# A change to a kernel

A Trainium2 kernel in raw Bass. Each change is traced through the code before it is run; then its result is given, and at the end why.

## The inputs

From the reference program:

~~~python
kernel_name = 'mk_decoder_preln_d1_seqx_r8_6cd3f8'
~~~

The reference program's inputs, by name, type and shape:

~~~text
x: float32 [8, 128, 256]
ctx_2048: float32 [8, 128, 256]
L0_attn_Wq: float32 [256, 256]
L0_attn_bq: float32 [256]
L0_attn_Wk: float32 [256, 64]
L0_attn_bk: float32 [64]
L0_attn_Wv: float32 [256, 64]
L0_attn_bv: float32 [64]
L0_attn_Wo: float32 [256, 256]
L0_attn_bo: float32 [256]
L0_ffn_gate_w: float32 [16, 256]
L0_ffn_sgate_w: float32 [1, 256]
L0_ffn_w13: float32 [16, 352, 256]
L0_ffn_w2: float32 [16, 256, 176]
L0_ffn_shared_gate_up_w: float32 [1408, 256]
L0_ffn_shared_down_w: float32 [256, 704]
~~~

## The kernel

This version passes the check below. Parts that the changes do not touch are left out, as marked.

~~~python
from contextlib import ExitStack
import numpy as np
import concourse.bass as bass
from concourse import mybir
F32 = mybir.dt.float32
F32R = mybir.dt.float32r
BF16 = mybir.dt.bfloat16
U32 = mybir.dt.uint32
U16 = mybir.dt.uint16
I32 = mybir.dt.int32
ALU = mybir.AluOpType
ACT = mybir.ActivationFunctionType
AX = mybir.AxisListType
B, T, D = 8, 128, 256
NH, DH, NG = 16, 16, 4
PAD = 32
BLK = 4
TILES = 4
STK = 64
KC = D // 128
QKV = NH * DH + 2 * NG * DH
ROT = NH * DH + NG * DH
TOPK = 4
NE, HE, HS = 16, 176, 704
SC = -(-HS // 128)
NCO = NE + 1
NG2 = NCO + 1
HALF = 512
NHALF = B * T // HALF
HB = B // NHALF
WROW = KC * 256 + D
GU = 2 * HE
REGION = B * T
ROWS = 64
NBLK = -(-((B * T * TOPK + NE * (ROWS - 1)) // ROWS) // 2)
RW = 3
RB = 4
PACK = 6
WORDS = -(-NBLK // PACK)
NEXP = WORDS * PACK
EMPTY = NE * REGION
PICKS = B * T * TOPK
YROW = PICKS + NBLK * 128
UNPLACED = float(2 ** 16)
XW = D + 2 * TOPK
NZERO = 3
LOT = 4
SCALE = DH ** -0.5
EPS = 1e-5
MASKED = -1e30
LATER = (slice(2, 4), slice(4, B))
WARM = (13, 3, 22, 3)
def decoder_layer(nc, x_in, ctx_in, ctxt_in, wqkv_in, bqkv_in, wo_in, bo_in, rope_in, masks_in, gate_in,
                  w13_in, w2_in, shared_in, ident_in, iota_in, tri_in, upto_in, picks_in, dump_in, packs_in, out):
    ctx = ExitStack()
    with ctx:
        def sb(name, shape, dt=F32):
            return ctx.enter_context(nc.sbuf_tensor(name, shape, dt))
        def bank(name, dt=F32):
            return ctx.enter_context(nc.psum_tensor(name, [128, 2048 // mybir.dt.size(dt)], dt))
        def sem(name):
            return ctx.enter_context(nc.semaphore(name))
        base = -(-nc.sbuf_base // 32) * 32
        cursor = [base]
        def place(name, shape, dt=F32):
            n = 1
            for extent in shape[1:]:
                n *= extent
            at = cursor[0]
            cursor[0] = at + -(-n * mybir.dt.size(dt) // 32) * 32
            return nc.alloc_sbuf_tensor_at(name, shape, dt, offset=at)
# ... lines 72 to 119 left out
        after = place("after", [NE, 2, 2 * NEXP])
# ... lines 121 to 188 left out
        cursor[0] = cross_at
        xb = place("xb", [128, RB, XW])
        w2 = place("w2", [128, NE, KC, D])
        xbt = place("xbt", [128, 2, KC, 128])
        sg = place("sg", [128, 2, HE])
        hb = place("hb", [128, 2, D])
        hbt = place("hbt", [128, 2, KC, 128])
        yb = place("yb", [128, RB, D])
        cursor[0] = max(cursor[0], after_cross)
        sb("slab", [128, (cursor[0] - base) // 4])
        x_slots = nc.dram_tensor("x_slots", [EMPTY + 128, XW], F32)
        y_picks = nc.dram_tensor("y_picks", [YROW, D], F32)
        keys_d = nc.dram_tensor("keys_d", [B, 2, 3, DH, 2 * BLK * 128], F32)
# ... lines 202 to 207 left out
        LOTS = (slice(0, LOT), slice(LOT, B - 1), slice(B - 1, B))
        LOGITS_AT, RANKS_AT, COUNTS_AT, TABLE_AT = (0, 0, 256), (128, 128, 296), 0, 16
        ps_r = [ps_x, ps_w, ps_w]
        def logits_of(i):
            n = LOTS[i].stop - LOTS[i].start
            return ps_r[i][:, LOGITS_AT[i]:LOGITS_AT[i] + NG2 * n].rearrange("p (b e) -> p b e", e=NG2)
        def ranks_of(i):
            n = LOTS[i].stop - LOTS[i].start
            return ps_r[i][:, RANKS_AT[i]:RANKS_AT[i] + NE * n].rearrange("p (b e) -> p b e", e=NE)
# ... lines 217 to 314 left out
        rows_added = sem("rows_added")
        xb_loaded = [sem(f"xb_loaded{r}") for r in range(RB)]
        w2_loaded = sem("w2_loaded")
        w2_odd_loaded = [sem(f"w2_odd_loaded{r}") for r in range(RW)]
        w13_odd_ready = sem("w13_odd_ready")
        yb_placed = [sem(f"yb_placed{r}") for r in range(RB)]
        hb_padded = sem("hb_padded")
        xbt_psum = sem("xbt_psum")
# ... lines 323 to 334 left out
        SELF, CROSS = 0, 1
        @block.sync
        def _(sp):
# ... lines 338 to 350 left out
            def store_keys(part, source):
                for half in range(2):
                    sp.dma_start(keys_d[:, half, part, :, :].rearrange("c d (q m) -> (d q) c m", q=BLK),
                                 source[64 * half:64 * half + 64, :, :].bitcast(F32)).then_inc(keys_stored, 16)
            def load_keys(c):
                if c:
                    sp.wait_ge(scores_psum[CROSS], 4 * c)
                for half in range(2):
                    sp.dma_start(ktc[STK * half:STK * half + 3 * DH, :, :, :].bitcast(F32).rearrange("p u j n -> p (u j n)"),
                                 keys_d[c, half].rearrange("s d m -> (s d) m")).then_inc(ktc_loaded, 16)
# ... lines 361 to 385 left out
            def load_down(n):
                if n >= RW:
                    sp.wait_ge(yb_psum, n - RW + 1)
                e = sp.value_load(table[0:1, n:n + 1], min_val=0, max_val=NE - 1)
                sp.dma_start(w2_odd[:, n % RW, :, :].rearrange("p k d -> p (k d)"),
                             w2_in[:, bass.ds(e, 1), :, :].rearrange("p e k d -> p (e k d)")).then_inc(w2_odd_loaded[n % RW], 16)
# ... lines 392 to 396 left out
            for n in range(NBLK):
                load_down(n)
            for r in range(RB):
                sp.wait_ge(yb_placed[r], 16 * len(range(r, NBLK, RB)))
            for b in range(B):
                sp.dma_start(yg[:, b, :, :], y_picks[T * TOPK * b:T * TOPK * (b + 1), :].rearrange("(p k) d -> p k d", k=TOPK)
# ... lines 403 to 408 left out
        def _(pool):
# ... lines 410 to 445 left out
            def inverse_deviation(kind, b):
                pool.wait_ge(ve_ready[kind], b + 1)
                pool.tensor_tensor(rstd2[:, kind:kind + 1], ve2[:, kind:kind + 1], expo[:, 0:1], ALU.pow
                                   ).then_inc(rstd_ready[kind], 1)
            def pad_context(c):
                if not isinstance(c, int) or c:
                    pool.wait_ge(values_psum[CROSS], 2 * c)
                pool.tensor_copy(c_pad[:, :, :, 0:DH],
                                 ctx_sb[:, bass.ds(c, 1), :].rearrange("p b (j g d) -> p (b j) g d", j=BLK, g=TILES)
                                 ).then_inc(c_pad_ready, 1)
            def split_shared(c):
                pool.wait_ge(sw_loaded, 16 * c + 16)
                pool.tensor_copy(sw_h[:, bass.ds(c, 1), :].rearrange("p c n -> p (c n)"), sw_raw[:, :]).then_inc(swh_ready, 1)
                pool.wait_ge(swh_ready, c + 1)
                pool.tensor_tensor(sw_l[:, bass.ds(c, 1), :].rearrange("p c n -> p (c n)"), sw_raw[:, :],
                                   sw_h[:, bass.ds(c, 1), :].rearrange("p c n -> p (c n)").bitcast(F32), ALU.subtract
                                   ).then_inc(swl_ready, 1)
            def keep_rows(b):
                pool.wait_ge(xn3_ready, b + 1)
                pool.tensor_copy(x[:, bass.ds(b, 1), 0:D].rearrange("p b d -> p (b d)"), xn3[:, :]).then_inc(xn3_kept, 1)
            def scatter(b):
                for k in range(TOPK):
                    pool.indirect_dma_start(x_slots[:, :], bass.IndirectOffsetOnAxis(slots[:, TOPK * b + k:TOPK * b + k + 1], 0),
                                            x[:, b, :], None).then_inc(scattered, 16)
            def iteration(t, cross_on, tail_on):
                if cross_on:
                    pad_context(t - 1)
                turn(t + 1)
                if tail_on:
                    inverse_deviation(CROSS, t - 2)
                    keep_rows(t - 2)
                    pool.wait_ge(qk_low, 2 * t + 4)
                    split_shared(t - 2)
                else:
                    pool.wait_ge(var1_ready, 2 + t)
                    pool.tensor_tensor(rstd1[:, LATER[t]], ve1[:, LATER[t]], expo[:, LATER[t]], ALU.pow
                                       ).then_inc(rstd1_ready, 1)
                inverse_deviation(SELF, t)
            iteration(0, False, False)
            iteration(1, True, False)
            with pool.Fori(2, B - 1) as t:
                iteration(t, True, True)
            pad_context(B - 2)
            pool.wait_ge(rows_zeroed, 16 * (NE + 1))
            pool.wait_ge(gate_loaded, 96)
            pool.wait_ge(xn3_kept, LOT)
            pool.wait_ge(slots_ready, 1)
            scatter(0)
            inverse_deviation(CROSS, B - 3)
            keep_rows(B - 3)
            split_shared(SC - 1)
            inverse_deviation(SELF, B - 1)
            scatter(1)
            pad_context(B - 1)
            inverse_deviation(CROSS, B - 2)
            keep_rows(B - 2)
            scatter(2)
            scatter(3)
            pool.wait_ge(xn3_kept, B - 1)
            pool.wait_ge(slots_ready, 2)
            scatter(4)
            inverse_deviation(CROSS, B - 1)
            keep_rows(B - 1)
            scatter(5)
            scatter(6)
            pool.wait_ge(xn3_kept, B)
            pool.wait_ge(slots_ready, 3)
            scatter(7)
            def place_rows(n):
                pool.wait_ge(yb_ready, n + 1)
                pool.wait_ge(ids_ready, n + 1)
                pool.indirect_dma_start(y_picks[:, :], bass.IndirectOffsetOnAxis(ids[:, n:n + 1], 0),
                                        yb[:, n % RB, :], None).then_inc(yb_placed[n % RB], 16)
            def gather_rows(n):
                if n >= RB:
                    pool.wait_ge(xbt_psum, n - RB + 1)
                    pool.wait_ge(ids_ready, n - RB + 1)
                pool.indirect_dma_start(xb[:, n % RB, :], None, x_slots[:, :],
                                        bass.IndirectOffsetOnAxis(rows[:, n:n + 1], 0)).then_inc(xb_loaded[n % RB], 16)
            pool.wait_ge(x3_ready, B)
            pool.wait_ge(table_ready, 1)
            pool.wait_ge(scattered, 16 * TOPK * B)
            for n in range(RB):
                gather_rows(n)
            for n in range(NBLK):
                if n + RB < NBLK:
                    gather_rows(n + RB)
                if n:
                    place_rows(n - 1)
            place_rows(NBLK - 1)
        @block.scalar
        def _(act):
            act.dma_start(ident[:, :], ident_in).then_inc(ident_loaded, 16)
            act.dma_start(bqkv[:, :], bqkv_in.partition_broadcast(128)).then_inc(rope_loaded, 16)
            act.dma_start(masks[:, :, :].bitcast(U16), masks_in).then_inc(masks_loaded, 16)
            act.dma_start(bo[:, :], bo_in.partition_broadcast(128)).then_inc(wo_loaded, 16)
            act.dma_start(wo[:, :, :], wo_in.rearrange("(k p) n -> p k n", p=128)).then_inc(wo_loaded, 16)
            def front_a(f):
                act.wait_ge(xt1_psum, f + 1)
                act.activation(xt1[:, :, :], ps_w[:, 0:KC * 128].rearrange("p (k n) -> p k n", k=KC), ACT.Copy
                               ).then_inc(xt1_ready, 1)
            def front_c(f, u):
                act.wait_ge(q_psum, 2 * f + u + 1)
                act.activation(qt[:, u, :, :], ps_q[:, :].rearrange("p (j n) -> p j n", j=BLK), ACT.Copy, scale=SCALE
                               ).then_inc(qt_ready, 1)
            def cross_q(c, u):
                act.wait_ge(qc_psum, 2 * c + u + 1)
                act.activation(qtc[:, u, :, :], ps_q[:, :].rearrange("p (j n) -> p j n", j=BLK), ACT.Copy, scale=SCALE
                               ).then_inc(qtc_ready, 1)
            def exps(kind, b, g):
                act.wait_ge(max_ready[kind], 4 * b + g + 1)
                for j in range(BLK):
                    ins = act.activation(probs[:, g, j, :], ps_s[g][:, 128 * j:128 * j + 128], ACT.Exp,
                                         bias=neg_max[:, g, j:j + 1])
                ins.then_inc(probs_ready[kind], 1)
            def take_probs_t(kind, b, g):
                act.wait_ge(probs_t_psum[kind], 4 * b + g + 1)
                act.activation(probs_t[:, g, :, :], ps_s[g].rearrange("p (j n) -> p j n", j=BLK), ACT.Copy
                               ).then_inc(probs_t_ready[kind][g // 2], 1)
            def take_values(kind, b):
                act.wait_ge(values_psum[kind], 2 * b + 2)
                act.activation((values_t if kind == SELF else values_tc)[:, :, :],
                               ps_o[:, :].rearrange("p (j n) -> p j n", j=BLK), ACT.Copy).then_inc(values_taken[kind], 1)
            def take_attn_t(b):
                act.wait_ge(attn_t_psum, b + 1)
                act.activation(attn_t[:, :, :], ps_x[:, 0:KC * 128].rearrange("p (k n) -> p k n", k=KC), ACT.Copy
                               ).then_inc(attn_t_ready, 1)
            def take_xth(b, source):
                act.wait_ge(xt3_psum, b + 1)
                act.activation(xth[:, :, bass.ds(b * T, T)],
                               source[:, 0:KC * 128].rearrange("p (k n) -> p k n", k=KC), ACT.Copy
                               ).then_inc(xth_ready, 1)
            def route_exps(i):
                bs = LOTS[i]
                act.wait_ge(shifted_ready, i + 1)
                act.activation(ex[:, bs, :], ex[:, bs, :], ACT.Exp).then_inc(exps_ready, 1)
                act.activation(ex_g[:, bs], logits_of(i)[:, :, NE], ACT.Exp, scale=-1.0).then_inc(exps_ready, 1)
            def iteration(t, cross_on, tail_on, lot=None):
                last = isinstance(t, int) and t == B - 1
                if tail_on:
                    take_values(CROSS, t - 2)
                if not last:
                    front_a(t + 1)
                for g in range(TILES):
                    exps(SELF, t, g)
                if lot is not None:
                    route_exps(lot)
                if cross_on:
                    cross_q(t - 1, 0)
                take_probs_t(SELF, t, 2)
                take_probs_t(SELF, t, 3)
                if cross_on:
                    cross_q(t - 1, 1)
                    exps(CROSS, t - 1, 0)
                take_values(SELF, t)
                if cross_on:
                    exps(CROSS, t - 1, 1)
                if tail_on:
                    take_xth(t - 2, ps_x)
                if cross_on:
                    exps(CROSS, t - 1, 2)
                    exps(CROSS, t - 1, 3)
                take_attn_t(t)
                if cross_on:
# ... lines 610 to 625 left out
            def gate(n):
                act.wait_ge(up_psum, 2 * n + 1)
                if n >= 2:
                    act.wait_ge(hid_ready, n - 1)
                act.activation(silu[:, n % 2, :], ps_g[n % 2][:, :], ACT.Silu).then_inc(silu_ready, 1)
            def high_hidden(n):
                act.wait_ge(hid_ready, n + 1)
                if n >= 2:
                    act.wait_ge(down_done, n - 1)
                act.activation(hid_h[:, n % 2, :], hid[:, n % 2, :], ACT.Copy).then_inc(hidh_ready, 1)
            def take_y(half):
                act.wait_ge(down_done, (half + 1) * SC)
                act.activation(y_t[:, 0, :], ps_y[0][:, :], ACT.Copy).then_inc(yt_ready, 1)
            take_values(CROSS, B - 2)
            for u in range(2):
                cross_q(B - 1, u)
            exps(CROSS, B - 1, 0)
            exps(CROSS, B - 1, 1)
            take_xth(B - 2, ps_x)
            exps(CROSS, B - 1, 2)
            exps(CROSS, B - 1, 3)
            route_exps(1)
            take_probs_t(CROSS, B - 1, 1)
            take_probs_t(CROSS, B - 1, 2)
            gate(0)
            take_values(CROSS, B - 1)
            high_hidden(0)
            gate(1)
            high_hidden(1)
            take_xth(B - 1, ps_w)
            gate(2)
            high_hidden(2)
            gate(3)
            route_exps(2)
            for n in range(3, SC):
                high_hidden(n)
                if n + 1 < SC:
                    gate(n + 1)
            take_y(0)
            def take_rows_t(n):
                act.wait_ge(xbt_psum, n + 1)
                if n >= 2:
                    act.wait_ge(gu_psum, n - 1)
                act.activation(xbt[:, n % 2, :, :], ps_xt[n % 2][:, 0:KC * 128].rearrange("p (k n) -> p k n", k=KC),
                               ACT.Copy).then_inc(xbt_ready, 1)
            def block_gate(n):
                act.wait_ge(gu_psum, n + 1)
                if n >= 2:
                    act.wait_ge(hb_ready, n - 1)
                act.activation(sg[:, n % 2, :], ps_gu[n % 2][:, 0:HE], ACT.Silu).then_inc(sg_ready, 1)
            def take_hidden_t(n):
                act.wait_ge(hbt_psum, n + 1)
                if n >= 2:
                    act.wait_ge(yb_psum, n - 1)
                act.activation(hbt[:, n % 2, :, :], ps_ht[n % 2][:, 0:KC * 128].rearrange("p (k n) -> p k n", k=KC),
                               ACT.Copy).then_inc(hbt_ready, 1)
            act.wait_ge(table_ready, 2)
            packed = [act.value_load(words[0:1, WORDS + i:WORDS + i + 1], min_val=0, max_val=NE ** PACK - 1) for i in range(WORDS)]
            number = act.alloc_register("expert_odd")
            def copy_up(n):
                act.reg_alu(number, packed[n // PACK], 4 * (n % PACK), ALU.logical_shift_right)
                act.reg_alu(number, number, NE - 1, ALU.bitwise_and)
                e = act.snap(number, min_val=0, max_val=NE - 1)
                if n >= 2:
                    act.wait_ge(gu_psum, n - 1)
                act.activation(w13_odd[:, n % 2, :, :], w13[:, bass.ds(e, 1), :, :].rearrange("p e k n -> p (e k) n"), ACT.Copy
                               ).then_inc(w13_odd_ready, 1)
            act.wait_ge(w13_loaded, 64)
            act.wait_ge(x2_ready, B)
            copy_up(0)
            copy_up(1)
            take_rows_t(0)
            take_rows_t(1)
            block_gate(0)
            copy_up(2)
            for n in range(NBLK):
                if n + 1 < NBLK:
                    block_gate(n + 1)
                take_hidden_t(n)
                if n + 2 < NBLK:
                    take_rows_t(n + 2)
                if n + 3 < NBLK:
                    copy_up(n + 3)
            gate(SC)
            for n in range(SC, 2 * SC):
                high_hidden(n)
                if n + 1 < 2 * SC:
                    gate(n + 1)
            take_y(1)
        @block.vector
        def _(dve):
            def one(ap, i):
                return ap[:, bass.ds(i, 1), :].rearrange("p b d -> p (b d)")
            links = [0]
            def link(ins):
                links[0] += 1
                ins.then_inc(chain1, 1)
                dve.wait_ge(chain1, links[0])
            def first_norms(bs):
                done = bs.start
                for b in range(bs.start, bs.stop):
                    dve.bn_stats(stat1[:, b, :], x[:, b, 0:D]).then_inc(stats1_ready, 1)
                for b in range(bs.start, bs.stop):
                    dve.wait_ge(stats1_ready, done + b + 1)
                    dve.bn_aggr(mv1[:, b, :], stat1[:, b, :]).then_inc(stats1_ready, 1)
                dve.wait_ge(stats1_ready, 2 * bs.stop)
                dve.tensor_scalar(ve1[:, bs], mv1[:, bs, 1], EPS, None, ALU.add).then_inc(var1_ready, 1)
            def front_n(f):
                if not isinstance(f, int) or f:
                    dve.wait_ge(xt1_psum, f)
                dve.tensor_scalar(xn1[:, :], one(x[:, :, 0:D], f), mv1[:, bass.ds(f, 1), 0], rstd1[:, bass.ds(f, 1)], ALU.subtract, ALU.mult).then_inc(xn1_ready, 1)
            def front_r(f):
                dve.wait_ge(qkv_psum, f + 1)
                dve.tensor_tensor(qkv[:, :], ps_w[:, 0:QKV], bqkv[:, :], ALU.add).then_inc(qkv_ready, 1)
            def stacks():
                nq = NH * DH
                return (qk[:, 0:nq].rearrange("p (h d) -> p h d", h=NH), qk[:, nq:ROT].rearrange("p (h d) -> p h d", h=NG),
                        q_stk[:, :, :].rearrange("p h (s d) -> p h s d", d=DH),
                        k_stk[:, :, :].rearrange("p h (s d) -> p h s d", d=DH))
            def front_p(f):
                queries, keys, q_parts, k_parts = stacks()
                dve.wait_ge(qk_ready, f + 1)
                dve.tensor_copy(q_parts[:, :, 0:2, :], queries.unsqueeze(2).broadcast_to([128, NH, 2, DH])
                                ).then_inc(qk_high, 1)
                dve.tensor_copy(k_parts[:, :, 0:3:2, :], keys.unsqueeze(2).broadcast_to([128, NG, 2, DH])
                                ).then_inc(qk_high, 1)
            def front_l(f):
                queries, keys, q_parts, k_parts = stacks()
                dve.wait_ge(qk_high, 2 * f + 2)
                dve.tensor_tensor(q_parts[:, :, 2, :], queries, q_parts[:, :, 0, :].bitcast(F32), ALU.subtract
                                  ).then_inc(qk_low, 1)
                dve.tensor_tensor(k_parts[:, :, 1, :], keys, k_parts[:, :, 0, :].bitcast(F32), ALU.subtract
                                  ).then_inc(qk_low, 1)
            def front_v(f):
                if not isinstance(f, int) or f:
                    dve.wait_ge(values_psum[SELF], 2 * f)
                dve.tensor_copy(v_pad[:, :, 0:DH], qkv[:, ROT:QKV].rearrange("p (g d) -> p g d", g=NG)
                                ).then_inc(v_ready, 1)
            def front_k(f):
                dve.wait_ge(k_psum, f + 1)
                dve.tensor_copy(kt[:, :, :], ps_w[:, 0:256].rearrange("p (u n) -> p u n", u=2)).then_inc(kt_ready, 1)
            def row_max(kind, b, g):
                dve.wait_ge(scores_psum[kind], 4 * b + g + 1)
                dve.tensor_reduce(neg_max[:, g, :], ps_s[g].rearrange("p (j n) -> p j n", j=BLK), AX.X, ALU.max,
                                  negate=True).then_inc(max_ready[kind], 1)
            def take_probs_t(kind, b, g):
                dve.wait_ge(probs_t_psum[kind], 4 * b + g + 1)
                dve.tensor_copy(probs_t[:, g, :, :], ps_s[g].rearrange("p (j n) -> p j n", j=BLK)
                                ).then_inc(probs_t_ready[kind][g // 2], 1)
            def normalise(kind, b, inverse, result):
                dve.wait_ge(rows_psum[kind], b + 1)
                heads = ps_o[:, :].rearrange("p (h c) -> p h c", h=NH)
                dve.reciprocal(inverse[:, :], heads[:, :, DH]).then_inc(inv_ready[kind], 1)
                dve.wait_ge(inv_ready[kind], b + 1)
                if kind == SELF:
                    heads = heads.rearrange("p (j g) c -> p j g c", j=BLK)
                    dve.tensor_tensor(result[:, :].rearrange("p (g j d) -> p j g d", g=NG, j=BLK), heads[:, :, :, 0:DH],
                                      inverse[:, :].rearrange("p (j g) -> p j g", j=BLK).unsqueeze(3).broadcast_to([128, BLK, NG, DH]),
# ... lines 784 to 788 left out
            def carry_wait(i):
                dve.memset(spare[:, i:i + 1], 0.0)
# ... lines 791 to 801 left out
            def cross_rows(b):
                normalise(CROSS, b, inv_c, attn_c)
                dve.wait_ge(attn_ready[CROSS], b + 1)
                dve.tensor_tensor(one(x2, b), attn_c[:, :], one(x2, b), ALU.add).then_inc(x3_ready, 1)
            def third_norm(b):
                dve.wait_ge(rstd_ready[CROSS], b + 1)
                dve.tensor_scalar(xn3[:, :], one(x2, b), mv2[:, CROSS, 0:1], rstd2[:, CROSS:CROSS + 1],
                                  ALU.subtract, ALU.mult).then_inc(xn3_ready, 1)
            def second_norm(b):
                dve.wait_ge(rstd_ready[SELF], b + 1)
                dve.tensor_scalar(xn2[:, :], one(x2, b), mv2[:, SELF, 0:1], rstd2[:, SELF:SELF + 1],
                                  ALU.subtract, ALU.mult).then_inc(xn2_ready, 1)
            def stack_queries(b):
                queries = xn2[:, :].rearrange("p (h d) -> p h d", h=NH)
                parts = qc_stk[:, :, :].rearrange("p h (s d) -> p h s d", d=DH)
                dve.wait_ge(xn2_ready, b + 1)
                dve.tensor_copy(parts[:, :, 0:3:2, :], queries.unsqueeze(2).broadcast_to([128, NH, 2, DH])
                                ).then_inc(xn2_high, 1)
                dve.wait_ge(xn2_high, b + 1)
                dve.tensor_tensor(parts[:, :, 1, :], queries, parts[:, :, 0, :].bitcast(F32), ALU.subtract
                                  ).then_inc(xn2_low, 1)
            def take_xtl(b, source):
                dve.wait_ge(xth_ready, b + 1)
                cols = bass.ds(b * T, T)
                dve.tensor_tensor(xtl[:, :, cols], source[:, 0:KC * 128].rearrange("p (k n) -> p k n", k=KC),
                                  xth[:, :, cols].bitcast(F32), ALU.subtract).then_inc(xtl_ready, 1)
            def over(ap, n):
                return ap.unsqueeze(2).broadcast_to([128, ap.shape[1], n])
            def route_shift(i):
                bs = LOTS[i]
                dve.wait_ge(logits_psum, i + 1)
                link(dve.tensor_reduce(top_l[:, bs], logits_of(i)[:, :, 0:NE], AX.X, ALU.max))
                dve.tensor_tensor(ex[:, bs, :], logits_of(i)[:, :, 0:NE], over(top_l[:, bs], NE), ALU.subtract
                                  ).then_inc(shifted_ready, 1)
# ... lines 836 to 852 left out
            def route_pick(i):
                bs = LOTS[i]
                nb = bs.stop - bs.start
                dve.tensor_tensor(coef[:, bs, :], top_v[:, bs, 0:TOPK], over(ex_inv[:, bs], TOPK), ALU.mult).then_inc(chain1, 1)
                links[0] += 1
                link(dve.tensor_tensor(picked[:, 0:nb, :, :], iota[:, :].unsqueeze(1).unsqueeze(1).broadcast_to([128, nb, TOPK, NE]),
                                       top_f[:, bs, 0:TOPK].unsqueeze(3).broadcast_to([128, nb, TOPK, NE]), ALU.is_equal))
                dve.tensor_reduce(mask[:, bs, :], picked[:, 0:nb, :, :].rearrange("p b k e -> p b e k"), AX.X, ALU.max
                                  ).then_inc(mask_ready, 1)
# ... lines 862 to 872 left out
            def iteration(t, cross_on, tail_on, lot=None):
                last = isinstance(t, int) and t == B - 1
                if cross_on:
                    second_norm(t - 1)
# ... lines 877 to 925 left out
                statistics(SELF, t)
                if isinstance(t, int) and t < B - 2:
                    dve.wait_ge(rstd1_ready, 2)
                if not isinstance(t, int) or t < B - 2:
# ... lines 930 to 959 left out
            def block_counts():
                dve.wait_ge(gate_loaded, 96)
                dve.wait_ge(counts_psum, 1)
                link(dve.tensor_scalar(counts_i[:, 0:1], ps_t[0:NE, COUNTS_AT:COUNTS_AT + 1], float(ROWS - 1), None, ALU.add))
                link(dve.tensor_scalar(counts_i[:, 1:2], counts_i[:, 0:1], 6, None, ALU.arith_shift_right))
                link(dve.tensor_copy(counts[:, 0:1], counts_i[:, 1:2]))
                dve.tensor_scalar(counts[:, 1:2], counts[:, 0:1], -float(ROWS), float(REGION), ALU.mult, ALU.add
                                  ).then_inc(counts_ready, 1)
            def blocks_after():
                dve.wait_ge(ends_psum, 1)
                numbers = upto[:, NE + 128:NE + 128 + 2 * NEXP]
                ends = ps_t[0:NE, COUNTS_AT + 2:COUNTS_AT + 3]
                dve.tensor_scalar(after[:, 0, :], numbers, ends, None, ALU.is_ge).then_inc(after_ready, 1)
                dve.tensor_scalar(after[:, 1, :], numbers, ends, counts[:, 1:2], ALU.is_ge, ALU.mult).then_inc(after_ready, 1)
# ... lines 974 to 988 left out
            def gated(n):
                dve.wait_ge(silu_ready, n + 1)
                dve.wait_ge(up_psum, 2 * n + 2)
                if n >= 2:
                    dve.wait_ge(hidh_ready, n - 1)
                    dve.wait_ge(hidl_ready, n - 1)
                dve.tensor_tensor(hid[:, n % 2, :], silu[:, n % 2, :], ps_u[n % 2][:, :], ALU.mult).then_inc(hid_ready, 1)
            def low_hidden(n):
                dve.wait_ge(hidh_ready, n + 1)
                dve.tensor_tensor(hid_l[:, n % 2, :], hid[:, n % 2, :], hid_h[:, n % 2, :].bitcast(F32), ALU.subtract
                                  ).then_inc(hidl_ready, 1)
            def finish(half):
                dve.wait_ge(down_done, (half + 1) * SC)
                dve.tensor_copy(y_t[:, 1, :], ps_y[1][:, :]).then_inc(yt_ready, 1)
            def add_shared(half, pair):
                m = 2 * half + pair
                dve.wait_ge(rows_turned, m + 1)
                for i in range(2):
                    b = 2 * m + i
                    ins = dve.scalar_tensor_tensor(x2[:, b, :], ps_rows[pair][:, D * i:D * i + D], sig[:, b:b + 1], x2[:, b, :],
                                                   ALU.mult, ALU.add)
                    ins.then_inc(rows_added, 1)
            second_norm(B - 1)
            stack_queries(B - 1)
            cross_rows(B - 2)
            statistics(CROSS, B - 2)
            third_norm(B - 2)
            row_max(CROSS, B - 1, 0)
            row_max(CROSS, B - 1, 1)
            take_xtl(B - 2, ps_x)
            row_max(CROSS, B - 1, 2)
            row_max(CROSS, B - 1, 3)
            route_shift(1)
            take_probs_t(CROSS, B - 1, 0)
            take_probs_t(CROSS, B - 1, 3)
            route_top(1)
            route_pick(1)
            gated(0)
            route_slots(1)
            cross_rows(B - 1)
            statistics(CROSS, B - 1)
            low_hidden(0)
            third_norm(B - 1)
            gated(1)
            low_hidden(1)
            take_xtl(B - 1, ps_w)
            gated(2)
            low_hidden(2)
            gated(3)
            route_shift(2)
            low_hidden(3)
            route_top(2)
            route_pick(2)
            gated(4)
            route_slots(2)
            low_hidden(4)
            block_counts()
            gated(5)
            blocks_after()
            low_hidden(5)
            block_table()
            dve.wait_ge(x3_ready, B)
            dve.memset(hb[:, :, HE:D], 0.0).then_inc(hb_padded, 1)
            finish(0)
            for pair in range(2):
                add_shared(0, pair)
            def block_hidden(n):
                dve.wait_ge(sg_ready, n + 1)
                if n >= 2:
                    dve.wait_ge(hbt_psum, n - 1)
                dve.tensor_tensor(hb[:, n % 2, 0:HE], sg[:, n % 2, :], ps_gu[n % 2][:, HE:GU], ALU.mult).then_inc(hb_ready, 1)
            def take_block(n):
                dve.wait_ge(yb_psum, n + 1)
                if n >= RB:
                    dve.wait_ge(yb_placed[n % RB], 16 * (n // RB))
                dve.tensor_copy(yb[:, n % RB, :], ps_yb[n % 2][:, 0:D]).then_inc(yb_ready, 1)
            def block_ids(n):
                dve.wait_ge(xb_loaded[n % RB], 16 * (n // RB + 1))
                link(dve.scalar_tensor_tensor(found[:, n % 2, :], xb[:, n % RB, D:D + TOPK], of_block[:, n:n + 1],
                                              xb[:, n % RB, D + TOPK:XW], ALU.is_equal, ALU.mult))
                link(dve.tensor_reduce(offset[:, n % 2:n % 2 + 1], found[:, n % 2, :], AX.X, ALU.add))
                dve.scalar_tensor_tensor(ids[:, n:n + 1], offset[:, n % 2:n % 2 + 1], UNPLACED, dump[:, n:n + 1], ALU.add, ALU.min
                                         ).then_inc(ids_ready, 1)
            dve.wait_ge(table_ready, 4)
            block_hidden(0)
            block_ids(0)
            for n in range(NBLK):
                if n + 1 < NBLK:
                    block_hidden(n + 1)
                if n + 1 < NBLK:
                    block_ids(n + 1)
                if n >= 1:
                    take_block(n - 1)
            take_block(NBLK - 1)
            def combine(first, last):
                for b, k in (divmod(i, TOPK) for i in range(first, last)):
                    if k == 0:
                        dve.wait_ge(gathered[b], 16)
                    ins = dve.scalar_tensor_tensor(x2[:, b, :], yg[:, b, k, :], coef[:, b, k:k + 1], x2[:, b, :],
                                                   ALU.mult, ALU.add)
                    if k == TOPK - 1 and b < HB:
                        ins.then_inc(x_out_ready, 1)
                    else:
                        link(ins)
            dve.wait_ge(rows_added, HB)
            gated(SC)
            for n in range(SC, 2 * SC):
                low_hidden(n)
                if n + 1 < 2 * SC:
                    gated(n + 1)
                combine(6 * (n - SC), min(6 * (n - SC) + 6, B * TOPK))
            finish(1)
            for pair in range(2):
                m = 2 + pair
                dve.wait_ge(rows_turned, m + 1)
                for i in range(2):
                    b = 2 * m + i
                    dve.scalar_tensor_tensor(x2[:, b, :], ps_rows[pair][:, D * i:D * i + D], sig[:, b:b + 1], x2[:, b, :],
                                             ALU.mult, ALU.add).then_inc(x_out_ready, 1)
        @block.tensor
        def _(pe):
            def front_a(f):
                pe.wait_ge(xn1_ready, f + 1)
                if not isinstance(f, int) or f >= 2:
                    pe.wait_ge(x2_ready, f - 1)
                for k in range(KC):
                    ins = pe.transpose(ps_w[:, 128 * k:128 * k + 128], xn1[:, 128 * k:128 * k + 128], ident[:, :])
                ins.then_inc(xt1_psum, 1)
            def front_b(f):
                pe.wait_ge(xt1_ready, f + 1)
                for k in range(KC):
                    ins = pe.matmul(ps_w[:, 0:QKV], xt1[:, k, :], wqkv[:, k, :], start=k == 0, stop=k == KC - 1)
                ins.then_inc(qkv_psum, 1)
            def stacked(parts, first):
                return parts[:, first:first + 2, :].rearrange("p h s -> p (h s)").bitcast(F32)
            def front_c(f, u):
                pe.wait_ge(qk_low, 2 * f + 2)
                if u:
                    pe.wait_ge(qt_ready, 2 * f + 1)
                elif not isinstance(f, int) or f >= 2:
                    pe.wait_ge(qtc_ready, 2 * (f - 1))
                for j in range(BLK):
                    first = 2 * BLK * u + 2 * j
                    ins = pe.transpose(ps_q[:, 128 * j:128 * j + 128], stacked(q_stk, first), ident[:, :])
                ins.then_inc(q_psum, 1)
                if u == 0:
                    for v in range(2):
                        ins = pe.transpose(ps_w[:, 128 * v:128 * v + 128], stacked(k_stk, 2 * v), ident[:, :])
                    ins.then_inc(k_psum, 1)
            def scores(kind, b, u):
                queries = qt if kind == SELF else qtc
                for g in (2 * u, 2 * u + 1):
                    pe.matmul(ps_s[g], ident_b[:, :], masks[:, kind, :], start=True, stop=False)
                for j in range(BLK):
                    for g in (2 * u, 2 * u + 1):
                        rows = slice(STK * (g % 2), STK * (g % 2) + STK)
                        keys = kt[rows, u, :] if kind == SELF else ktc[rows, u, j, :]
                        ins = pe.matmul(ps_s[g][:, 128 * j:128 * j + 128], queries[rows, u, j, :], keys,
                                        start=False, stop=j == BLK - 1)
                        if j == BLK - 1:
                            ins.then_inc(scores_psum[kind], 1)
            def transpose_probs(kind, b, g):
                pe.wait_ge(probs_ready[kind], 4 * b + g + 1)
                for j in range(BLK):
                    ins = pe.transpose(ps_s[g][:, 128 * j:128 * j + 128], probs[:, g, j, :], ident[:, :])
                ins.then_inc(probs_t_psum[kind], 1)
            def values(kind, b, u):
                pe.wait_ge(probs_t_ready[kind][u], 2 * b + 2)
                pe.wait_ge(v_ready, b + 1)
                for g in (2 * u, 2 * u + 1):
                    out_rows = slice(PAD * g, PAD * g + PAD)
                    ins = pe.matmul(ps_o[out_rows, :], v_pad[:, g, :],
                                    probs_t[:, g, :, :].rearrange("p j n -> p (j n)"), start=True, stop=True)
                ins.then_inc(values_psum[kind], 1)
# ... lines 1163 to 1172 left out
            def turn_values(kind, b):
                pe.wait_ge(values_taken[kind], b + 1)
                for j in range(BLK):
                    ins = pe.transpose(ps_o[:, 128 * j:128 * j + 128], (values_t if kind == SELF else values_tc)[:, j, :],
                                       ident[:, :])
                ins.then_inc(rows_psum[kind], 1)
            def turn_attn(b):
                pe.wait_ge(attn_ready[SELF], b + 1)
                for k in range(KC):
                    ins = pe.transpose(ps_x[:, 128 * k:128 * k + 128], attn[:, 128 * k:128 * k + 128], ident[:, :])
                ins.then_inc(attn_t_psum, 1)
            def project(b):
                pe.wait_ge(attn_t_ready, b + 1)
                if isinstance(b, int) and b == B - 1:
                    pe.wait_ge(x2_ready, b)
                else:
                    pe.wait_ge(kt_ready, b + 2)
                for k in range(KC):
                    ins = pe.matmul(ps_w[:, 0:D], attn_t[:, k, :], wo[:, k, :], start=k == 0, stop=k == KC - 1)
                ins.then_inc(wo_psum, 1)
# ... lines 1193 to 1202 left out
            def third_norm(b, target):
                pe.wait_ge(xn3_ready, b + 1)
                for k in range(KC):
                    ins = pe.transpose(target[:, 128 * k:128 * k + 128], xn3[:, 128 * k:128 * k + 128], ident[:, :])
                ins.then_inc(xt3_psum, 1)
            def three(outs, pairs_h, pairs_l, first, last):
                n = len(pairs_h)
                todo = [(pairs_h[k][0], pairs_h[k][1]) for k in range(n)]
                todo += [(pairs_h[k][0], pairs_l[k][1]) for k in range(n)]
                todo += [(pairs_l[k][0], pairs_h[k][1]) for k in range(n)]
                for i, (w, m) in enumerate(todo):
                    ins = pe.matmul(outs, w, m, start=first and i == 0, stop=last and i == len(todo) - 1,
                                    skip_group_check=not (first and last))
                return ins
            def logits(i):
# ... lines 1218 to 1242 left out
            def iteration(t, cross_on, tail_on, lot=None):
                c = t - 1
                last = isinstance(t, int) and t == B - 1
                pe.wait_ge(qt_ready, 2 * t + 1)
                pe.wait_ge(kt_ready, t + 1)
# ... lines 1248 to 1303 left out
            def count_experts():
                for b in range(B):
                    ins = pe.matmul(ps_t[0:NE, COUNTS_AT:COUNTS_AT + 1], mask[:, b, :], tri[:, 1, 0:1],
                                    start=b == 0, stop=b == B - 1)
                ins.then_inc(counts_psum, 1)
            def block_ends():
                pe.wait_ge(counts_ready, 1)
                pe.matmul(ps_t[0:NE, COUNTS_AT + 2:COUNTS_AT + 3], upto[:, 0:NE], counts[:, 0:1], start=True, stop=True
                          ).then_inc(ends_psum, 1)
# ... lines 1313 to 1335 left out
            def keep_clock(n):
                for _ in range(n):
                    pe.matmul(ps_s[0], zero_b[:, 0:128], zero_b[:, 0:HALF], start=True, stop=True)
# ... lines 1339 to 1360 left out
            def down(n):
                c = n % SC
                pe.wait_ge(hidl_ready, n + 1)
                for m in range(KC):
                    rows = slice(KC * 256 + 128 * m, KC * 256 + 128 * m + 128)
                    ins = three(ps_y[m][:, :], [(sw_h[:, c, rows], hid_h[:, n % 2, :])],
                                [(sw_l[:, c, rows], hid_l[:, n % 2, :])], c == 0, c == SC - 1)
                ins.then_inc(down_done, 1)
            def turn_rows(half, pair):
                m = 2 * half + pair
                pe.wait_ge(yt_ready, 2 * half + 2)
                for i in range(2):
                    for k in range(KC):
                        at = T * (2 * pair + i)
                        ins = pe.transpose(ps_rows[pair][:, D * i + 128 * k:D * i + 128 * k + 128], y_t[:, k, at:at + T],
                                           ident[:, :])
                ins.then_inc(rows_turned, 1)
# ... lines 1378 to 1392 left out
            rows_of(1)
            ranks(1)
            turn_values(CROSS, B - 1)
            rows_of(2)
            pe.wait_ge(attn_ready[CROSS], B)
            down(0)
            third_norm(B - 1, ps_w)
            rows_of(3)
            down(1)
            logits(2)
            rows_of(4)
            down(2)
            ranks(2)
            count_experts()
            rows_of(5)
            down(3)
            block_ends()
            down(4)
            block_table()
            down(5)
            pe.wait_ge(table_ready, 2)
            for pair in range(2):
                turn_rows(0, pair)
            packed = [pe.value_load(words[0:1, i:i + 1], min_val=0, max_val=NE ** PACK - 1) for i in range(WORDS)]
            experts = {}
            def unpack(n):
                r = pe.alloc_register(f"expert{n}")
                pe.reg_alu(r, packed[n // PACK], 4 * (n % PACK), ALU.logical_shift_right)
                pe.reg_alu(r, r, NE - 1, ALU.bitwise_and)
                experts[n] = pe.snap(r, min_val=0, max_val=NE - 1)
            unpack(0)
            unpack(1)
            def turn_block(n):
                pe.wait_ge(xb_loaded[n % RB], 16 * (n // RB + 1))
                if n >= 2:
                    pe.wait_ge(xbt_ready, n - 1)
                for k in range(KC):
                    ins = pe.transpose(ps_xt[n % 2][:, 128 * k:128 * k + 128], xb[:, n % RB, 128 * k:128 * k + 128], ident[:, :])
                ins.then_inc(xbt_psum, 1)
            def block_up(n):
                pe.wait_ge(xbt_ready, n + 1)
                if n >= 2:
                    pe.wait_ge(hb_ready, n - 1)
                pe.wait_ge(w13_odd_ready, n + 1)
                for k in range(KC):
                    pe.matmul(ps_gu[n % 2][0:ROWS, 0:GU], xbt[:, n % 2, k, 0:ROWS],
                              w13[:, bass.ds(experts[n], 1), k, :].rearrange("p e n -> p (e n)"), start=k == 0, stop=k == KC - 1)
                    ins = pe.matmul(ps_gu[n % 2][ROWS:128, 0:GU], xbt[:, n % 2, k, ROWS:128], w13_odd[:, n % 2, k, :],
                                    start=k == 0, stop=k == KC - 1)
                ins.then_inc(gu_psum, 1)
            def turn_hidden(n):
                pe.wait_ge(hb_ready, n + 1)
                if n >= 2:
                    pe.wait_ge(hbt_ready, n - 1)
                for k in range(KC):
                    ins = pe.transpose(ps_ht[n % 2][:, 128 * k:128 * k + 128], hb[:, n % 2, 128 * k:128 * k + 128], ident[:, :])
                ins.then_inc(hbt_psum, 1)
            def block_down(n):
                pe.wait_ge(hbt_ready, n + 1)
                pe.wait_ge(w2_odd_loaded[n % RW], 16 * (n // RW + 1))
                if n >= 2:
                    pe.wait_ge(yb_ready, n - 1)
                for k in range(KC):
                    pe.matmul(ps_yb[n % 2][0:ROWS, 0:D], hbt[:, n % 2, k, 0:ROWS],
                              w2[:, bass.ds(experts[n], 1), k, :].rearrange("p e n -> p (e n)"), start=k == 0, stop=k == KC - 1)
                    ins = pe.matmul(ps_yb[n % 2][ROWS:128, 0:D], hbt[:, n % 2, k, ROWS:128], w2_odd[:, n % RW, k, :],
                                    start=k == 0, stop=k == KC - 1)
                ins.then_inc(yb_psum, 1)
            pe.wait_ge(hid_ready, SC)
            pe.wait_ge(w13_loaded, 64)
            pe.wait_ge(hb_padded, 1)
            turn_block(0)
            turn_block(1)
            block_up(0)
            pe.wait_ge(rows_added, HB)
            pe.wait_ge(w2_loaded, 64)
            for n in range(NBLK):
                if n + 1 < NBLK:
                    block_up(n + 1)
                if n + 2 < NBLK:
                    unpack(n + 2)
                turn_hidden(n)
                if n + 2 < NBLK:
                    turn_block(n + 2)
                if n >= 1:
                    block_down(n - 1)
            block_down(NBLK - 1)
            pe.wait_ge(xbt_ready, NBLK)
            pe.wait_ge(hb_ready, NBLK)
            rows_of(SC)
            pe.wait_ge(hbt_ready, NBLK)
            for n in range(SC, 2 * SC):
                if n + 1 < 2 * SC:
                    rows_of(n + 1)
                down(n)
            pe.wait_ge(yb_ready, NBLK)
            for pair in range(2):
                turn_rows(1, pair)
def bf16_bits(table):
    return (table.astype(np.float32).view(np.uint32) >> 16).astype(np.uint16)
def lay_out(inputs):
    a = {k: np.asarray(v) for k, v in inputs.items()}
    f = np.float32
    got = {"x_in": a["x"], "ctx_in": a["ctx_2048"]}
    keys = a["ctx_2048"].reshape(B, T, BLK, 2, 2, DH).transpose(4, 5, 3, 2, 0, 1)
    keys = keys.reshape(2, DH, BLK, 2, B, T).transpose(0, 1, 2, 4, 3, 5)
    got["ctxt_in"] = keys.reshape(128, B, 2 * T)
    heads = np.arange(NH).reshape(2, 2, BLK).transpose(0, 2, 1).reshape(-1)
    columns = (heads[:, None] * DH + np.arange(DH)).reshape(-1)
    got["wqkv_in"] = np.concatenate([a["L0_attn_Wq"][:, columns], a["L0_attn_Wk"], a["L0_attn_Wv"]], axis=1)
    got["bqkv_in"] = np.concatenate([a["L0_attn_bq"][columns], a["L0_attn_bk"], a["L0_attn_bv"]])
    got["wo_in"] = a["L0_attn_Wo"]
    got["bo_in"] = a["L0_attn_bo"]
    half = DH // 2
    freq = (1.0 / f(10000.0) ** (np.arange(half, dtype=f) * f(2.0) / f(DH))).astype(f)
    angle = (np.arange(T, dtype=f)[:, None] * freq[None, :]).astype(f)
    cos, sin = np.cos(angle).astype(f), np.sin(angle).astype(f)
    heads = ROT // DH
    got["rope_in"] = np.stack([np.tile(np.concatenate([cos, cos], 1), (1, heads)),
                               np.tile(np.concatenate([-sin, sin], 1), (1, heads))], axis=1).astype(f)
    i, j = np.arange(T)[:, None], np.arange(T)[None, :]
    seen = [(i >= j) & ((j >= i - 64) | (j < 4)), i >= j]
    got["masks_in"] = np.stack([np.tile(np.where(s, 0.0, MASKED), (1, BLK)) for s in seen], axis=1)
    got["masks_in"] = bf16_bits(got["masks_in"])
    got["gate_in"] = np.concatenate([a["L0_ffn_gate_w"], a["L0_ffn_sgate_w"], np.zeros((1, D), f)]).T
    w13, w2 = a["L0_ffn_w13"], a["L0_ffn_w2"]
    got["w13_in"] = w13.transpose(0, 2, 1).reshape(NE, KC, 128, GU).transpose(2, 0, 1, 3)
    none = np.zeros((NE, KC * 128 - HE, D), f)
    got["w2_in"] = np.concatenate([w2.transpose(0, 2, 1), none], axis=1).reshape(NE, KC, 128, D).transpose(2, 0, 1, 3)
    none = np.zeros((SC * 128 - HS, D), f)
    shared = a["L0_ffn_shared_gate_up_w"]
    g = np.concatenate([shared[:HS], none])
    u = np.concatenate([shared[HS:], none])
    d = np.concatenate([a["L0_ffn_shared_down_w"].T, none])
    gu = np.stack([g.reshape(SC, 128, KC, 128), u.reshape(SC, 128, KC, 128)], axis=1)
    gu = gu.transpose(0, 4, 3, 1, 2).reshape(SC, 128, KC * 256)
    got["shared_in"] = np.concatenate([gu, d.reshape(SC, 128, D)], axis=2)
    got["tri_in"] = bf16_bits(np.stack([i.T > i, np.ones((T, T))], axis=0).transpose(1, 0, 2).astype(f))
    n = np.arange(2 * NEXP, dtype=f)
    e = np.arange(NE)
    got["upto_in"] = np.concatenate([e[:, None] <= e[None, :], np.ones((NE, 128)), np.tile(n, (NE, 1))], axis=1).astype(f)
    pick = np.arange(PICKS, dtype=f).reshape(B, T, TOPK) - f(UNPLACED)
    got["picks_in"] = pick.transpose(1, 0, 2)
    p, m = np.arange(128)[:, None], np.arange(NBLK)[None, :]
    got["dump_in"] = np.concatenate([PICKS + p + 128 * m, ROWS * (2 * m + p // ROWS), p % ROWS], axis=1).astype(f)
    got["packs_in"] = (float(NE) ** (n % PACK)).astype(f)[None, :]
    got["ident_in"] = np.eye(128, dtype=f)
    got["iota_in"] = np.arange(NE, dtype=f)
    return {k: np.ascontiguousarray(v) for k, v in got.items()}
def kernel(**inputs):
    import concourse.bacc as bacc
    from concourse.bass_utils import run_bass_kernel_spmd
    arrays = lay_out(inputs)
    nc = bacc.Bacc("TRN2", target_bir_lowering=False, num_devices=1)
    args = {k: nc.dram_tensor(f"{k}_dram", v.shape, mybir.dt.from_np(v.dtype), kind="ExternalInput").ap()
            for k, v in arrays.items()}
    out = nc.dram_tensor("out_dram", (B, T, D), F32, kind="ExternalOutput").ap()
    decoder_layer(nc, out=out, **args)
    r = run_bass_kernel_spmd(nc, [{f"{k}_dram": v for k, v in arrays.items()}], core_ids=[0])
    return r.results[0]["out_dram"]
~~~

## The check

Each version is built for the chip and then run in the instruction-level simulator with its race detector on. The run must end, and the outputs must be finite and agree with the reference within bounds. A version can fail by a data race, a semaphore race, a deadlock, NaN or inf, wrong values, a read of memory that it has not written, or a refusal by the build. The simulator fills memory that was never written with NaN and refuses most reads of bytes that still belong to an earlier tile.

## Change 1, to the kernel above

~~~diff
--- before.py
+++ after.py
@@ -527,12 +527,13 @@
             pool.wait_ge(scattered, 16 * TOPK * B)
             for n in range(RB):
                 gather_rows(n)
-            for n in range(NBLK):
-                if n + RB < NBLK:
-                    gather_rows(n + RB)
-                if n:
-                    place_rows(n - 1)
-            place_rows(NBLK - 1)
+            for n in range(RB, NBLK):
+                gather_rows(n)
+                if n % 2 == 0 and n >= RB + 2:
+                    place_rows(n - RB - 2)
+                    place_rows(n - RB - 1)
+            for n in range(NBLK - RB, NBLK):
+                place_rows(n)
         @block.scalar
         def _(act):
             act.dma_start(ident[:, :], ident_in).then_inc(ident_loaded, 16)
@@ -697,15 +698,21 @@
             take_rows_t(0)
             take_rows_t(1)
             block_gate(0)
+            take_rows_t(2)
             copy_up(2)
-            for n in range(NBLK):
-                if n + 1 < NBLK:
-                    block_gate(n + 1)
-                take_hidden_t(n)
-                if n + 2 < NBLK:
-                    take_rows_t(n + 2)
+            for n in range(0, NBLK, 2):
+                block_gate(n + 1)
                 if n + 3 < NBLK:
                     copy_up(n + 3)
+                if n + 2 < NBLK:
+                    block_gate(n + 2)
+                take_hidden_t(n)
+                take_hidden_t(n + 1)
+                for i in (n + 3, n + 4):
+                    if i < NBLK:
+                        take_rows_t(i)
+                if n + 4 < NBLK:
+                    copy_up(n + 4)
             gate(SC)
             for n in range(SC, 2 * SC):
                 high_hidden(n)
@@ -1072,13 +1079,14 @@
             dve.wait_ge(table_ready, 4)
             block_hidden(0)
             block_ids(0)
-            for n in range(NBLK):
-                if n + 1 < NBLK:
-                    block_hidden(n + 1)
-                if n + 1 < NBLK:
-                    block_ids(n + 1)
-                if n >= 1:
+            for n in range(0, NBLK, 2):
+                for i in (n + 1, n + 2):
+                    if i < NBLK:
+                        block_hidden(i)
+                        block_ids(i)
+                if n:
                     take_block(n - 1)
+                take_block(n)
             take_block(NBLK - 1)
             def combine(first, last):
                 for b, k in (divmod(i, TOPK) for i in range(first, last)):
@@ -1464,18 +1472,25 @@
             turn_block(0)
             turn_block(1)
             block_up(0)
+            unpack(2)
+            turn_block(2)
             pe.wait_ge(rows_added, HB)
             pe.wait_ge(w2_loaded, 64)
-            for n in range(NBLK):
-                if n + 1 < NBLK:
-                    block_up(n + 1)
-                if n + 2 < NBLK:
-                    unpack(n + 2)
+            for n in range(0, NBLK, 2):
+                for i in (n + 1, n + 2):
+                    if i < NBLK:
+                        block_up(i)
+                for i in (n + 3, n + 4):
+                    if i < NBLK:
+                        unpack(i)
                 turn_hidden(n)
-                if n + 2 < NBLK:
-                    turn_block(n + 2)
-                if n >= 1:
+                turn_hidden(n + 1)
+                for i in (n + 3, n + 4):
+                    if i < NBLK:
+                        turn_block(i)
+                if n:
                     block_down(n - 1)
+                block_down(n)
             block_down(NBLK - 1)
             pe.wait_ge(xbt_ready, NBLK)
             pe.wait_ge(hb_ready, NBLK)
~~~

### Trace

1. The hunks in order.
   - Pool: the interleaved gather/place loop becomes gathers 4 to NBLK-1, with pairs of `place_rows` on even n, then a final range of places. It touches `xb`, `yb`, `ids`, `xb_loaded`, `yb_placed`, and waits on `yb_ready`, `ids_ready`, `xbt_psum`.
   - Scalar: `take_rows_t(2)` moves ahead of the loop, and the loop steps by two over `block_gate`, `copy_up`, `take_hidden_t`, `take_rows_t` (`xbt`, `sg`, `hbt`, `w13_odd`, two slots each).
   - Vector: two `block_hidden`/`block_ids` per trip, then two `take_block` (`hb`, `found`, `offset`, `ids`, `yb`).
   - Tensor: `unpack(2)` and `turn_block(2)` move ahead of the loop, which then goes in pairs (`ps_xt`, `ps_gu`, `ps_ht`, `ps_yb`, `experts`).

2. Constants. PICKS = 8·128·4 = 4096. NE·(ROWS-1) = 16·63 = 1008. The sum 5104 over 64, rounded up, is 80; half is NBLK = 40. WORDS = 7, NEXP = 42. NBLK is even, so the last pair trip has n = 38, and the unguarded `block_gate(n + 1)`, `take_hidden_t(n + 1)` and `turn_hidden(n + 1)` use block 39, which exists.

3. Coverage of the compute calls.
   - Scalar: gates are 0 ahead, then (1,2), (3,4), ..., (37,38), 39. Rows are 0, 1, 2 ahead, then (3,4), ..., (37,38) at n = 34, 39 at n = 36. `copy_up` is 0, 1, 2, then 3 and 4 at n = 0, up to 39 at n = 36. Each appears once and ascending.
   - Tensor: `block_up` is 0, then (1,2), ..., 39; `turn_block` is 0, 1, 2, then (3,4), ..., 39; `block_down` is 0, (1,2), ..., (37,38), 39.
   - Vector: `take_block` is 0, (1,2), ..., (37,38), then 39.
   The cumulative semaphore counts therefore still name the same blocks.

4. Do the first trips block? Ahead of the loop, `turn_block(2)` needs `xb_loaded[2]` 16 and `xbt_ready` 1, and scalar supplies the latter by `take_rows_t(0)`. `take_rows_t(2)` needs `xbt_psum` 3 and `gu_psum` 1. Trip 0: `block_up(1)` needs `w13_odd_ready` 2, `block_up(2)` needs `xbt_ready` 3, `hb_ready` 1 and `w13_odd_ready` 3, all supplied ahead. `block_hidden(2)` needs `sg_ready` 3 and `hbt_psum` 1, which `turn_hidden(0)` gives after `block_up(2)`. `turn_block(4)` needs gather 4, which needs `xbt_psum` 1 and `ids_ready` 1. `block_down(0)` then lets `take_block(0)` go. No cycle here.

5. A general trip t, with t = 10. Tensor `block_up(12)` needs `xbt_ready` 13: scalar trip 8 did rows 11 and 12. It needs `w13_odd_ready` 13: `copy_up(12)` was in trip 8 too. `take_hidden_t(11)` needs `yb_psum` 10, from `block_down(9)` in tensor trip 10, behind `turn_block(14)`. That needs `xbt_ready` 13, already there, and gather 14. Gather 14 needs `xbt_psum` 11 and `ids_ready` 11, both from trip 8 or earlier, and comes after places 6 and 7 (at Pool n = 12). Place 7 needs `take_block(7)`, in vector trip 8. `take_block(10)` needs place 6, already issued. The steady state moves.

6. Are reused slots protected? `take_rows_t(2)` overwrites `xbt` slot 0 after `gu_psum` 1, the completion of `block_up(0)`. `turn_block(2)` overwrites `ps_xt[0]` after `xbt_ready` 1. `copy_up(4)` overwrites `w13_odd` slot 0 after `gu_psum` 3. `turn_hidden(n+1)` waits `hbt_ready` n. `take_block` waits `yb_placed` before rewriting a `yb` slot. Those waits sit inside the helpers and travel with them. `turn_block(2)` ahead of `rows_added` uses a bank `turn_block(0)` had already used at that place. `unpack(2)` precedes `block_up(2)`. Nothing unordered shows up.

7. Pool coverage: which blocks are placed? `if n % 2 == 0 and n >= RB + 2:` first holds at n = 6, giving `place_rows(0)` and `place_rows(1)`. At n = 8 it gives 2 and 3; at n = 36, 30 and 31. The last even n in `range(RB, NBLK)` is 38, giving 38-4-2 = 32 and 38-4-1 = 33. n = 39 is odd. The closing `for n in range(NBLK - RB, NBLK):` runs 36, 37, 38, 39. Blocks 34 and 35 are never placed: 38 scatters for 40 blocks.

8. Who depends on them? `take_block(n)` has `dve.wait_ge(yb_placed[n % RB], 16 * (n // RB))`. Block 34 has slot 2, block 35 slot 3. `take_block(36)` wants `yb_placed[0]` 144: blocks 0, 4, ..., 32 are nine, 144, met. `take_block(37)` wants `yb_placed[1]` 144: 1, 5, ..., 33 are nine, met. `take_block(38)` wants `yb_placed[2]` 16·9 = 144: blocks 2, 6, ..., 30 are eight, 128. The ninth increment could only come from `place_rows(38)`.

9. Can `place_rows(38)` go first? It does `pool.wait_ge(yb_ready, n + 1)`, that is 39, which is the completion of `take_block(38)`. At that point `yb_ready` is 38. Pool waits for vector and vector for Pool, with 128 against 144. No other printed line increments `yb_placed[2]`. The cycle does not depend on timing or data.

10. Does anything stop sooner? `block_down(38)` wants `yb_ready` 37 and `block_down(39)` wants 38, both reached through `take_block(37)`. Places 36 and 37 go through. So the stop is at vector's `take_block(38)`. Independently, SP waits for `yb_placed[2]` and `yb_placed[3]` at 16·10 = 160, and slots 2 and 3 can have at most nine increments each, 144. The gathers into `yg` could never begin, nor the combine.

11. Weighing. The pair schedule of scalar, vector and tensor closes in its counts and slot waits. The omitted places 34 and 35 would also leave rows of `y_picks` unwritten, but no reader is reached, since execution halts first. The circular wait is certain on every schedule, so the forecast is a deadlock at `take_block(38)` against `place_rows(38)`.

Verdict before the run: it deadlocks (chance of passing: 2 in 100).

### Result

The version deadlocked.

~~~text
DeadlockException: Deadlock detected!
simulate(): machine quiescent with 18 timeline(s) still parked — deadlock:
  Core 0: DVE waits for PL, PL waits for DVE.
  The program has branches, so an instruction said to be still to come may never run.
  Core 0: DVE is stuck at I-4044 (TensorCopy, kernel.py:1071): yb_placed2 (Sem225) is 128 and must be >= 144. PL I-1506 (DMACopy, kernel.py:517) would add 16, but comes 2 instructions after I-1503, where PL is stuck.
  Core 0: PL is stuck at I-1503 (EventSemaphore, just before kernel.py:517): yb_ready (Sem236) is 38 and must be >= 39. DVE I-4044 (TensorCopy, kernel.py:1071) would add 1, but DVE is stuck at it; 1 more instruction would add to it.
  Core 0: ACT is stuck at I-2857 (EventSemap
~~~

## Trying a fix

Steps 7 to 9 found it: `place_rows` skips blocks 34 and 35, so DVE at `take_block(38)` sees `yb_placed2` at 128 against 144, and PL at `place_rows(38)` sees `yb_ready` at 38 against 39. The closing range must start at 34; the ACT line is cut.

~~~diff
--- before.py
+++ after.py
@@ -533,5 +533,5 @@
                     place_rows(n - RB - 2)
                     place_rows(n - RB - 1)
-            for n in range(NBLK - RB, NBLK):
+            for n in range(NBLK - RB - 2, NBLK):
                 place_rows(n)
         @block.scalar
~~~

The loop places 0 to 33 and the closing range now 34 to 39, each once, so slots 2 and 3 reach 144 before `take_block(38)` and `take_block(39)`, and 160 at the end. Place 35 needs `block_down(35)`, behind `turn_block(39)`; gather 39 precedes it on Pool, so no new cycle. The slot waits travel with the helpers. What remains is a race in the tail that the stop hid, or a fault in left-out lines. Chance of passing: 90 in 100.

The patched version passed the check.

The run confirms that placing blocks 34 and 35 removes the deadlock, and the tail races that the forecast feared did not appear; the patched version was not run on a chip. The patch cures the fault and gives up nothing of the paired schedule. "The closing range must start at 34" is too strong: the two calls could equally stand between the loop and a closing range that still starts at 36.

## Why change 1 failed

A wait for at least a count needs increments that add up to that count, from instructions that do not themselves stand behind the wait; here each block owes its slot one scatter. Before the change, `place_rows(n - 1)` inside the loop and `place_rows(NBLK - 1)` after it left no block out.

A chip would hang as well (not run): the two waits are in the code, and the Trainium skill's page on debugging hangs lists unsatisfiable semaphore waits as a cause of hangs.

The trace in hindsight. The forecast was right, and steps 7 to 9 decided it. Step 2 has an intermediate value wrong: it rounds 5104 over 64 up to 80, while the code floors it to 79 and then rounds the half up. NBLK is 40 either way, so nothing after it changes. The result settles that Pool passed places 36 and 37, as step 10 said. The passing run supports the findings of steps 3 to 6 on the paired schedule of the other engines, within the simulator. The unwritten rows of `y_picks` for blocks 34 and 35, named in step 11, have the same root and are absent from the patched version, which places both.

To carry over. When a producer or consumer loop is regrouped with a lag and a tail, list the last index issued inside the loop and the first of the tail. Where every index is to be issued once and in order, they must be consecutive: each index left out between them leaves its slot semaphore one scatter short (16 here), and an overlap issues a block twice.
